# A change to a kernel

A Trainium2 kernel in raw Bass. Each change is traced through the code before it is run; then its result is given, and at the end why.

## The inputs

From the reference program:

~~~python
kernel_name = 'mk_macaron_d1_jaxref_r8_cc437e'
_drawn_inputs = setup_inputs
def setup_inputs(seed: int=0):
    np.random.seed(seed)
    _w = jnp.asarray
    def _L0_attn_setup():
        import jax, jax.numpy as jnp
        import numpy as np
        B, S, HID, NH, BS = (1, 256, 128, 16, 64)
        D = HID // NH
        THRESH = 0.01
        SCALE = D ** (-0.5)
        key = jax.random.key(seed)
        ks = jax.random.split(key, 5)
        wscale = 1.0 / np.sqrt(HID)
        x = jax.random.normal(ks[0], (B, S, HID), dtype=jnp.float32)
        wq = jax.random.normal(ks[1], (HID, HID), dtype=jnp.float32) * wscale
        wk = jax.random.normal(ks[2], (HID, HID), dtype=jnp.float32) * wscale
        wv = jax.random.normal(ks[3], (HID, HID), dtype=jnp.float32) * wscale
        wo = jax.random.normal(ks[4], (HID, HID), dtype=jnp.float32) * wscale
        return {'x': x, 'wq': wq, 'wk': wk, 'wv': wv, 'wo': wo}
    _L0_attn_in = _L0_attn_setup()
    def _L0_ffn_setup():
        import jax, jax.numpy as jnp
        import numpy as np
        TOPK = 4
        key = jax.random.key(seed)
        ks = jax.random.split(key, 9)
        B, T, D = (4, 256, 128)
        E, H = (32, 128)
        HS = H * TOPK
        s = lambda k, shape, fan: jax.random.normal(k, shape, dtype=jnp.float32) / np.sqrt(fan)
        return {'x': jax.random.normal(ks[0], (B, T, D), dtype=jnp.float32), 'router_w': s(ks[1], (E, D), D), 'router_bias': jnp.zeros((E,), dtype=jnp.float32), 'gate_w': s(ks[2], (E, H, D), D), 'up_w': s(ks[3], (E, H, D), D), 'down_w': s(ks[4], (E, D, H), H), 'sgate_w': s(ks[5], (HS, D), D), 'sup_w': s(ks[6], (HS, D), D), 'sdown_w': s(ks[7], (D, HS), HS)}
    _L0_ffn_in = _L0_ffn_setup()
    _d = {'L0_attn_x': _L0_attn_in['x'], 'L0_attn_wq': _L0_attn_in['wq'], 'L0_attn_wk': _L0_attn_in['wk'], 'L0_attn_wv': _L0_attn_in['wv'], 'L0_attn_wo': _L0_attn_in['wo'], 'L0_ffn_router_w': _L0_ffn_in['router_w'], 'L0_ffn_router_bias': _L0_ffn_in['router_bias'], 'L0_ffn_gate_w': _L0_ffn_in['gate_w'], 'L0_ffn_up_w': _L0_ffn_in['up_w'], 'L0_ffn_down_w': _L0_ffn_in['down_w'], 'L0_ffn_sgate_w': _L0_ffn_in['sgate_w'], 'L0_ffn_sup_w': _L0_ffn_in['sup_w'], 'L0_ffn_sdown_w': _L0_ffn_in['sdown_w']}
    _x0 = _d['L0_attn_x']
    _d['L0_attn_x'] = jax.random.normal(jax.random.fold_in(jax.random.key(seed), 1), (8, 512, 128), dtype=_x0.dtype)
    del _x0
    return _d
def setup_inputs(seed=0):
    import zlib
    import numpy as np
    out = dict(_drawn_inputs(seed))
    spreads = {'L0_ffn_router_bias': (0.0, 0.1)}
    factors = {}
    for name, (base, spread) in spreads.items():
        noise = np.random.default_rng([zlib.crc32(name.encode()), seed]).standard_normal(out[name].shape)
        drawn = base * np.exp(spread * noise) if base else spread * noise
        out[name] = jnp.asarray(drawn.astype(out[name].dtype))
    for name, factor in factors.items():
        out[name] = (out[name] * factor).astype(out[name].dtype)
    return out
~~~

## The kernel

This version passes the check below. Parts that the changes do not touch are left out, as marked.

~~~python
import concourse.bass as bass
from concourse import mybir
from contextlib import ExitStack
FP32 = mybir.dt.float32
BF16 = mybir.dt.bfloat16
U32 = mybir.dt.uint32
I32 = mybir.dt.int32
ALU = mybir.AluOpType
ACT = mybir.ActivationFunctionType
AX = mybir.AxisListType.X
P = 128
D = 128
NH, HD = 16, 8
# ... lines 14 to 18 left out
E, K, H, HS = 32, 4, 128, 512
# ... lines 20 to 23 left out
        self.engine, self.sem, self.n, self.off = engine, sem, 0, 0
# ... lines 25 to 41 left out
def build(nc, x, wqkv, wo, rw, rb, wgu, wd, sg, su, sd, out):
    T = x.shape[0]
    NB = T // 4
    CH = 2
    CT = T // CH
    TG = CT // 4
    BLK = (CT * P * K + E * (P - 1)) // P
# ... lines 49 to 51 left out
    with ctx:
        def sb(name, shape, dt=FP32):
            return ctx.enter_context(nc.sbuf_tensor(name, shape, dt))
        def sem(name):
            return ctx.enter_context(nc.semaphore(name))
# ... lines 57 to 61 left out
        X = sb("X", [P, T, D])
# ... lines 63 to 71 left out
        identf = sb("identf", [P, P])
# ... lines 73 to 85 left out
        arena_g = sb("arena_g", [P, CT * K * D])
        arena_n = sb("arena_n", [P, T * D])
        arena_o = sb("arena_o", [P, 2 * NH * 4 * 72])
        HC = CT // 2
        G0 = arena_g[:, :].rearrange("p (t k d) -> p t k d", t=CT, k=K)
        G1 = [m[:, 0:HC * K * D].rearrange("p (t k d) -> p t k d", t=HC, k=K) for m in (wd_s, arena_o)]
# ... lines 92 to 96 left out
        XNT = arena_n
        XN = arena_o[:, 0:T * D].rearrange("p (t d) -> p t d", t=T)
# ... lines 99 to 108 left out
        beside_xn = Carve(arena_o, T * D)
# ... lines 110 to 122 left out
        OH = beside_xn.take(K * E * CT // 2, BF16).rearrange("p (k e t) -> p k e t", k=K, e=E)
        OHP = work_g.take(K * E * CT).rearrange("p (k e t) -> p k e t", k=K, e=E)
# ... lines 125 to 127 left out
        topw = sb("topw", [P, CT, K])
        zsum = sb("zsum", [P, CT])
        wsum = sb("wsum", [P, CT])
        GW = [sb(f"GW{c}", [P, CT, K]) for c in range(CH)]
        posf = sb("posf", [P, K, CT])
        pack = sb("pack", [P, GR])
        pos = [sb(f"pos{c}", [P, K, CT], U32) for c in range(CH)]
# ... lines 135 to 154 left out
        qk_hi, qk_mid, qk_lo = ([in_g.take(256, BF16) for n in range(2)] for _ in range(3))
# ... lines 156 to 161 left out
        MN0, MN1, MX0, AL0, MX1, AL1, tmp = (in_n.take(512).rearrange("p (i h j) -> p i h j", i=4, h=NH) for _ in range(7))
# ... lines 163 to 181 left out
        def bank(n):
            return banks[:, n, :]
        s_x = [sem(f"s_x{c}") for c in range(CH)]
        s_w = sem("s_w")
        s_we = sem("s_we")
        s_zero = sem("s_zero")
        s_cst = sem("s_cst")
# ... lines 189 to 194 left out
        f_xn = sem("f_xn")
        f_tx = sem("f_tx")
        f_xnt = sem("f_xnt")
        f_log = sem("f_log")
# ... lines 199 to 205 left out
        f_pos = sem("f_pos")
        h_g = sem("h_g")
        h_s = sem("h_s")
        h_m = sem("h_m")
        h_y = sem("h_y")
        h_x = sem("h_x")
        e_scat = [sem(f"e_scat{c}") for c in range(CH)]
        e_xg = [sem(f"e_xg{s}") for s in range(2)]
        e_tx = sem("e_tx")
        e_xt = sem("e_xt")
        e_gu = sem("e_gu")
        e_s = sem("e_s")
        e_h = sem("e_h")
        e_th = sem("e_th")
        e_ht = sem("e_ht")
# ... lines 221 to 227 stand in the diff
        a_stat = sem("a_stat")
        a_sqrt = sem("a_sqrt")
        a_xa = sem("a_xa")
        a_tx = sem("a_tx")
        a_xt = sem("a_xt")
        a_qk = sem("a_qk")
        a_hi = sem("a_hi")
        a_rest = sem("a_rest")
        a_sum = sem("a_sum")
        a_parts = sem("a_parts")
        a_nat = sem("a_nat")
        a_natc = sem("a_natc")
        a_sd = sem("a_sd")
        a_kmd = sem("a_kmd")
        a_mb = sem("a_mb")
# ... lines 243 to 261 left out
        a_oc = sem("a_oc")
# ... lines 263 to 266 left out
        t_kr = sem("t_kr")
        t_w = sem("t_w")
        t_ao = sem("t_ao")
        t_at = sem("t_at")
        t_atc = sem("t_atc")
        t_op = sem("t_op")
        t_x = sem("t_x")
        s_out = sem("s_out")
        STK = 26 * 16
        AH = 4
        def steps():
            yield None, 0, [(-2, "P"), (-1, "AP"), (0, "BAP")]
            yield 2, 1, [(1, "TBAP"), (2, "TBAP")]
            yield None, 0, [(5, "TBAP"), (6, "TBA"), (7, "TB")]
# ... lines 281 to 286 stand in the diff
            for c in range(CH):
                sp.dma_start(X[:, c * CT:(c + 1) * CT, :], x[c * CT:(c + 1) * CT].rearrange("t p d -> p t d")).then_inc(s_x[c], 16)
            for dst, src in ((rw_s, rw), (rb_s, rb.rearrange("(a e) -> a e", a=1).to_broadcast([P, E])),
                             (sg_s, sg), (su_s, su), (wqkv_s, wqkv), (wo_s, wo)):
                sp.dma_start(dst[:, :], src).then_inc(s_w, 16)
            sp.dma_start(sd_s[:, :, :], sd).then_inc(s_w, 16)
            sp.wait_ge(s_zt, 1)
            for c in range(CH):
                for n in range(BLK // 16):
                    sp.dma_start(XS[c][n * 16 * P:(n + 1) * 16 * P, :].rearrange("(b p) d -> p b d", p=P),
                                 zero_t.rearrange("p (b d) -> p b d", d=D)).then_inc(s_zero, 16)
            sp.dma_start(wgu_s[:, :], wgu).then_inc(s_we, 16)
            sp.dma_start(wd_s[:, :], wd).then_inc(s_we, 16)
            def load_group(c, q, g, s):
                src = XS[c][bass.ds(g * 512, 512), :].rearrange("(b p) d -> p b d", p=P)
                sp.dma_start(XG[s][:, :, :], src).then_inc(e_xg[s], 16)
            def store_group(c, q, g, s):
                sp.wait_ge(e_yc, q * GR + g + 1)
                dst = YS[c][bass.ds(g * 512, 512), :].rearrange("(b p) d -> p b d", p=P)
                sp.dma_start(dst, YG[s][:, :, :]).then_inc(e_st[s], 16)
            def ffn(f):
                for c in range(CH):
                    q = CH * f + c
                    sp.wait_ge(e_scat[c], (f + 1) * CT * K * 16)
                    for s in range(2):
                        if q:
                            sp.wait_ge(e_tx, q * GR)
                        load_group(c, q, s, s)
                    def reload(i, s):
                        sp.wait_ge(e_tx, q * GR + 2 * i + s + 1)
# ... lines 317 to 320 left out
                    with sp.Fori(2, GR // 2 - 1) as i:
# ... lines 322 to 327 left out
            sp.wait_ge(e_yc, CH * GR)
            for s in range(2):
                for par in range(2):
                    dst = KS[s][64 * par + 48:64 * par + 56, :].rearrange("p (a n) -> p a n", n=512)
                    sp.dma_start(dst, key_block[:, :].unsqueeze(1).to_broadcast([8, 8, 512])).then_inc(a_cdma, 16)
                    dst = KS[s][64 * par + 56:64 * par + 59, :].rearrange("p (a n) -> p a n", n=512)
                    sp.dma_start(dst, ones_b[0:3, :].unsqueeze(1).to_broadcast([3, 8, 512])).then_inc(a_cdma, 16)
            def step(b, what):
                c, a = b.plus(2), b.plus(1)
                if "P" in what:
                    sp.wait_ge(a_parts, 2 * (c.index + 1))
                    for n in range(2):
                        for m, part in enumerate((qk_hi[n], qk_mid[n], qk_lo[n])):
                            sp.dma_start(qk_parts[c.slot][3 * n + m], part[:, :]).then_inc(a_dw, 16)
                if "A" in what:
                    sp.wait_ge(a_mtc, a.index + 1)
                    sp.dma_start(max_rows[a.slot], mrows[:, :]).then_inc(a_mw, 16)
                    sp.wait_ge(a_mw, 16 * (a.index + 1))
                    for par in range(2):
                        src = max_rows[a.slot].rearrange("(m h) n -> m h n", m=3)[:, par::2, :]
                        dst = QS[a.slot][64 * par + 56:64 * par + 59, :].rearrange("p (a n) -> p a n", n=512)
                        sp.dma_start(dst, src).then_inc(a_mr[a.slot], 16)
                if "P" in what:
                    sp.wait_ge(a_mbt, c.index + 1)
                    sp.dma_start(mask_rows[c.slot], mbt[:, :]).then_inc(a_dw, 16)
                    sp.wait_ge(a_dw, 7 * 16 * (c.index + 1))
                    if "B" in what:
                        sp.wait_ge(a_pv, NH * (b.index + 1))
                    for n, (stack, terms) in enumerate(((QS, (0, 0, 0, 1, 1, 2)), (KS, (0, 1, 2, 0, 1, 0)))):
                        for par in range(2):
                            for row, m in enumerate(terms):
# ... lines 359 to 361 left out
                                sp.dma_start(dst, src).then_inc(a_stk[c.slot], 16)
                    for par in range(2):
                        src = mask_rows[c.slot].rearrange("(h j) n -> j h n", j=8)[:, par::2, :]
                        dst = QS[c.slot][64 * par + 48:64 * par + 56, :].rearrange("p (a n) -> p a n", n=512)
                        sp.dma_start(dst, src).then_inc(a_stk[c.slot], 16)
            for rounds, _, part in steps():
                if rounds is None:
                    for k, what in part:
                        step(Batch(k), what)
                else:
                    with sp.Fori(0, rounds) as i:
                        for k, what in part:
                            step(Batch(k, i), what)
            sp.wait_ge(a_pv, NH * NB)
# ... lines 376 to 386 stand in the diff
            g = nc.gpsimd
            g.memset(zero_t, 0.0).then_inc(s_zt, 1)
            g.memset(eps_c[:, :], EPS)
            g.memset(ones_b[:, :], 1.0)
            g.memset(ones_f[:, :], 1.0)
            g.memset(identf[:, :], 0.0)
            g.memset(identb[:, :], 0.0)
            g.memset(block_diag[:, :, :], 0.0)
            g.memset(diag_sel[:, :, :], 0.0)
            g.memset(reset_e[:, :], 1.0)
            g.memset(pack[:, :], 0.0)
            ch.link(g.iota(iota_e[:, :], pattern=[[1, E]], base=0, channel_multiplier=0,
                           allow_small_or_imprecise_dtypes=True))
            g.iota(iota_p[:, :], pattern=[[0, 1]], base=0, channel_multiplier=1, allow_small_or_imprecise_dtypes=True)
# ... lines 401 to 407 left out
            for m in (identf, identb):
# ... lines 409 to 430 left out
            g.tensor_scalar(diag_bias[:, :, :], diag_sel[:, :, :], -1.0, BIG, ALU.add, ALU.mult).then_inc(s_cst, 1)
            def scatter(f, c):
# ... lines 433 to 435 left out
                    pool.wait_ge(s_zero, 16 * CH * (BLK // 16))
                if f:
                    pool.wait_ge(e_tx, CH * GR)
                for t in range(CT):
                    for k in range(K):
                        pool.indirect_dma_start(
                            XS[c], bass.IndirectOffsetOnAxis(ap=pos[c][:, k, t:t + 1], axis=0),
                            XN[:, c * CT + t, :], None).then_inc(e_scat[c], 16)
            def gather(f, c, tiles=range(CT)):
                q = CH * f + c
                if 0 in tiles:
                    for s in range(2):
                        pool.wait_ge(e_st[s], 16 * (q + 1) * (GR // 2))
                for t in tiles:
# ... lines 450 to 456 stand in the diff
            gather(0, 1, range(0, 4))
            pool.wait_ge(e_comb, CT)
            for s in range(2):
                last = g.memset(VA[s], 0.0)
            ch.link(last)
            for s in range(2):
                for half in range(2):
                    o = VA[s][:, :, :, 9 * half + 8:9 * half + 9].rearrange("p i h c -> p (i h) c")
                    last = g.tensor_scalar(o, ones_f[:, 0:4 * NH].unsqueeze(2), half_sel[:, half:half + 1], None, ALU.mult)
            ch.link(last)
            def values(b):
                pool.wait_ge(a_natc, 4 * (b.index + 1))
                pool.nop(nofuse=True)
                for i in range(4):
# ... lines 471 to 488 left out
            def step(b, what):
                a, c, t = b.plus(1), b.plus(2), b.plus(-1)
                if "T" in what:
                    weigh(t)
                if "A" in what:
                    if "T" in what:
# ... lines 495 to 503 left out
            for rounds, _, part in steps():
                if rounds is None:
                    for k, what in part:
                        step(Batch(k), what)
                else:
                    with pool.Fori(0, rounds) as i:
                        ch.enter(i, per)
                        for k, what in part:
                            step(Batch(k, i), what)
                        ch.leave(rounds)
            weigh(Batch(NB - 1))
            for c in range(CH):
                scatter(1, c)
            for c in range(CH):
                gather(1, c)
        @block.scalar
        def _(act):
# ... lines 521 to 535 stand in the diff
                        n = 4 * (CH * TG * f + g) + j
                        m = 4 * (g - c * TG) + j
                        act.wait_ge(h_g, n + 1)
                        if n >= 2:
                            act.wait_ge(h_m, n - 1)
# ... lines 541 to 546 stand in the diff
            def experts(f, c):
                q = CH * f + c
                def xt(g, s):
                    act.wait_ge(e_tx, q * GR + g + 1)
                    copy(XT[s][:, :], bank(4)).then_inc(e_xt, 1)
                def silu(g, s):
                    act.wait_ge(e_gu, q * GR + g + 1)
                    v = banks[:, 2 * s:2 * s + 2, :].rearrange("p a (b c) -> p (a b) c", c=256)
                    o = SG[s][:, :].rearrange("p (b c) -> p b c", b=4)
                    nc.scalar.activation(o, v[:, :, 0:128], ACT.Silu).then_inc(e_s, 1)
                def y(g, s):
                    act.wait_ge(e_y, q * GR + g + 1)
                    yg = YG[s][:, :, :].rearrange("p b d -> p (b d)")
                    copy(yg, bank(6 + s)).then_inc(e_yc, 1)
                def store_buffer(i, s):
# ... lines 562 to 581 left out
            def tail_copy(t, b0):
                act.wait_ge(t_at, t.index + 1)
                copy(AOT[:, :], b0).then_inc(t_atc, 1)
# ... lines 585 to 591 left out
            def take_ot(b, h, n):
# ... lines 593 to 595 left out
                copy(OT, bank(5)).then_inc(a_otc, 1)
            def take_o(b, h, n):
                act.wait_ge(a_ot, n + h + 1)
                o = O[b.slot][:, h, :, :, :].rearrange("p i (j a) c -> p (i j) (a c)", a=2)
                copy(o, bank(4).rearrange("p (m c) -> p m c", c=32)[:, :, 0:18]).then_inc(a_oc, 1)
            def step(b, what):
                a, c, t = b.plus(1), b.plus(2), b.plus(-1)
                n = NH * b.index
                if b.k == 0:
                    act.wait_ge(e_comb, CH * CT)
                for h in range(NH + 2):
                    if "B" in what:
                        if h >= 2:
                            take_ot(b, h - 2, n)
                        if h < NH:
                            probs(b, h, n)
                        if h >= 2:
                            take_o(b, h - 2, n)
                    if h == 0 and "P" in what:
                        act.wait_ge(a_stat, c.index + 1)
                        nc.scalar.activation(rstd[:, 0:4], mv[:, 0:4, 1], ACT.Sqrt, bias=eps_c[:, :]).then_inc(a_sqrt, 1)
                    if h == 8 and "P" in what:
                        act.wait_ge(a_tx, c.index + 1)
# ... lines 619 to 624 stand in the diff
                            if m == 0 and c.k >= 1:
                                act.wait_ge(a_dw, 7 * 16 * c.index)
                            copy(qk_hi[m][:, :], bank(m)).then_inc(a_hi, 1)
                    if h == 14 and "A" in what:
                        act.wait_ge(a_mt, a.index + 1)
                        nc.scalar.activation(mrows[:, :], bank(6).bitcast(BF16)[0:3 * NH, 0:512], ACT.Copy).then_inc(a_mtc, 1)
                        act.wait_ge(a_pd, a.index + 1)
                        mx = MX[a.slot].rearrange("p i h j -> p (i h j)")
                        nc.scalar.activation(mx, mx, ACT.Exp, scale=SCALE)
                        e = ediag[a.slot][:, :, :]
                        nc.scalar.activation(e, e, ACT.Exp, scale=SCALE).then_inc(a_pe, 1)
                    if h in (15, 16) and "P" in what:
                        for i in (2 * h - 30, 2 * h - 29):
                            act.wait_ge(a_nat, 4 * c.index + i + 1)
                            if i == 0 and c.k >= 1:
                                act.wait_ge(a_va, c.index)
                            nat = NAT[:, i, :, :, :].rearrange("p a h d -> p (a h d)")
                            copy(nat, bank(i % 2)[:, 0:384]).then_inc(a_natc, 1)
                    if h == 17 and "P" in what:
# ... lines 644 to 651 stand in the diff
            for rounds, _, part in steps():
                if rounds is None:
                    for k, what in part:
                        step(Batch(k), what)
                else:
                    with act.Fori(0, rounds) as i:
# ... lines 658 to 664 stand in the diff
        @block.vector
        def _(dve):
            v = nc.vector
            ch = Chain(dve, dch)
            def normalise(f, c):
                q = CH * f + c
                if f == 0:
                    dve.wait_ge(s_x[c], 16)
                    if c == 0:
                        dve.wait_ge(s_cst, 1)
                        dve.wait_ge(s_w, 7 * 16)
                for t in range(CT):
                    last = v.bn_stats(stats[:, t, :], X[:, c * CT + t, :])
                ch.link(last)
# ... lines 679 to 684 stand in the diff
                    for t in range(4 * n, 4 * n + 4):
# ... lines 686 to 691 stand in the diff
            def route(f, c):
                q = CH * f + c
                for t in range(CT):
                    last = v.max(top8[:, t, :], L[:, t, :])
                ch.link(last)
                yield
                for t in range(CT):
                    last = v.max_index(idx8[:, t, :], top8[:, t, :], L[:, t, :])
                ch.link(last)
                ch.link(v.tensor_copy(idxf[:, :, :], idx8[:, :, :]))
                yield
                v.tensor_tensor(L, L, top8[:, :, 0:1].to_broadcast([P, CT, E]), ALU.subtract).then_inc(f_lm, 1)
                v.tensor_tensor(OH[:, :, :, :],
                                iota_e[:, :].unsqueeze(1).unsqueeze(3).to_broadcast([P, K, E, CT]),
                                idxf[:, :, 0:K].rearrange("p t k -> p k t").unsqueeze(2).to_broadcast([P, K, E, CT]),
                                ALU.is_equal).then_inc(f_oh, 1)
                yield
# ... lines 709 to 713 left out
                yield
                for k in range(K):
                    last = v.tensor_tensor(OHP[:, k, :, :], OH[:, k, :, :], EX.rearrange("p t e -> p e t"), ALU.mult)
                ch.link(last)
                yield
# ... lines 719 to 723 left out
                ch.link(v.tensor_tensor(topw[:, :, :], topw[:, :, :],
                                        wsum[:, :].unsqueeze(2).to_broadcast([P, CT, K]), ALU.mult))
                ch.link(v.tensor_scalar(GW[c][:, :, :], topw[:, :, :], 0.5, None, ALU.mult))
                yield
# ... lines 728 to 739 left out
                yield
                v.tensor_tensor(place, bank(5), scan, ALU.add).then_inc(dch, 1)
                ch.n += 1
                dve.wait_ge(dch, ch.n)
                ch.link(v.tensor_tensor(place, place, tot, ALU.subtract))
                pl3 = place.rearrange("p (e t) -> p e t", e=E)
                ch.link(v.tensor_tensor(pl3, pl3, begin[:, :].unsqueeze(2).to_broadcast([P, E, CT]), ALU.add))
                for k in range(K):
                    last = v.tensor_tensor(OHP[:, k, :, :], OH[:, k, :, :], pl3, ALU.mult)
                ch.link(last)
                yield
                ch.link(v.tensor_reduce(posf[:, :, :], OHP[:, :, :, :].rearrange("p k e t -> p k t e"), AX, ALU.add))
                v.tensor_copy(pos[c][:, :, :], posf[:, :, :]).then_inc(f_pos, 1)
                yield
                dve.wait_ge(f_ebt, q + 1)
                v.tensor_copy(ids[c][:, :], bank(4)[0:1, 0:GR]).then_inc(f_ids, 1)
                yield
# ... lines 757 to 762 stand in the diff
                    dve.wait_ge(h_y, base + g + 1)
                    xg = X[:, 4 * g:4 * g + 4, :].rearrange("p t d -> p (t d)")
                    v.scalar_tensor_tensor(xg, bank(6), 0.5, xg, ALU.mult, ALU.add).then_inc(h_x, 1)
                for g in range(c * TG, (c + 1) * TG):
                    for j in range(4):
                        n = 4 * (base + g) + j
                        m = 4 * (g - c * TG) + j
                        dve.wait_ge(h_s, n + 1)
                        if j == 0 and g >= 2:
                            dve.wait_ge(h_y, base + g - 1)
                        v.tensor_tensor(SHT[g % 2][:, j, :], SH[j % 2][:, :], bank(2 + j % 2), ALU.mult).then_inc(h_m, 1)
                        if f == 1 and c == 0:
                            if m == LAST_TAIL["t1"]:
                                tail1(t)
                            if m == LAST_TAIL["t2"]:
                                tail2(t, bank(7))
                            if m == LAST_TAIL["t3"]:
                                tail3(t, bank(5))
                            for i in range(4):
                                if m == LAST_TAIL["t4"][i]:
                                    tail4(t, i)
                            if m == LAST_TAIL["t5"]:
                                tail5(t, bank(5))
# ... lines 786 to 791 stand in the diff
            def experts(f, c):
                q = CH * f + c
                def mul(g, s):
                    dve.wait_ge(e_s, q * GR + g + 1)
                    u = banks[:, 2 * s:2 * s + 2, :].rearrange("p a (b c) -> p (a b) c", c=256)
                    v.tensor_tensor(HG[s][:, :, :], SG[s][:, :].rearrange("p (b c) -> p b c", b=4), u[:, :, 128:256],
                                    ALU.mult).then_inc(e_h, 1)
                def ht(g, s):
                    dve.wait_ge(e_th, q * GR + g + 1)
                    v.tensor_copy(HT[s][:, :], bank(5)).then_inc(e_ht, 1)
                mul(0, 0)
                mul(1, 1)
                ht(0, 0)
                with dve.Fori(1, GR // 2) as i:
                    ht(2 * i - 1, 1)
                    mul(2 * i, 0)
                    ht(2 * i, 0)
                    mul(2 * i + 1, 1)
# ... lines 810 to 817 stand in the diff
                            last = v.scalar_tensor_tensor(xt, G[c][t][:, k, :], GW[c][:, t, k:k + 1], xt, ALU.mult, ALU.add)
                            if k == K - 1:
                                last.then_inc(e_comb, 1)
                        if k < K - 1:
                            ch.link(last)
            BJ = [P, 4, NH, 8]
            def tail1(t):
                o, s = O[t.slot], t.slot
                dve.wait_ge(a_oc, NH * (t.index + 1))
                dve.wait_ge(a_pe, t.index + 1)
                v.tensor_reduce(lsum[:, :, :], o[:, :, :, :, 8].rearrange("p h i j -> p i h j"), AX, ALU.add)
                ch.link(v.scalar_tensor_tensor(dcor[:, :, :], adiag[s][:, :, :], 1.0, ediag[s][:, :, :],
                                               ALU.subtract, ALU.mult))
                ch.link(v.tensor_tensor(lsum[:, :, :], lsum[:, :, :], dcor[:, :, :], ALU.subtract))
# ... lines 832 to 861 left out
            def tail5(t, b1):
                dve.wait_ge(t_op, t.index + 1)
                xg = X[:, bass.ds(4 * t.index, 4), :].rearrange("p t d -> p (t d)")
# ... lines 865 to 890 left out
            def normalise_rows(c):
                for j in range(4):
                    last = v.bn_stats(stats[:, j, :], X[:, bass.ds(4 * c.index + j, 1), :].rearrange("p a d -> p (a d)"))
# ... lines 894 to 900 left out
                for j in range(4):
                    last = v.tensor_scalar(xa[:, j, :], X[:, bass.ds(4 * c.index + j, 1), :].rearrange("p a d -> p (a d)"),
# ... lines 903 to 929 left out
            def step(b, what):
                a, c, t = b.plus(1), b.plus(2), b.plus(-1)
                if "T" in what:
                    tail1(t)
                if "P" in what:
                    normalise_rows(c)
                if "T" in what:
                    tail2(t, bank(6))
                    tail3(t, bank(7))
                for h in range(NH):
                    if "A" in what:
                        maxima(a, h)
                    if "T" in what:
                        if h in (3, 5, 7, 9):
# ... lines 944 to 955 stand in the diff
            combine(0, 0)
            dve.wait_ge(e_comb, CT)
            per = 2 * PER_DVE
            for rounds, _, part in steps():
                if rounds is None:
                    for k, what in part:
                        if k == 0:
                            combine(0, 1)
                            dve.wait_ge(e_comb, CH * CT)
                        step(Batch(k), what)
                else:
                    with dve.Fori(0, rounds) as i:
                        ch.enter(i, per)
                        for k, what in part:
# ... lines 970 to 976 stand in the diff
            combine(1, 0)
            combine(1, 1)
        @block.tensor
        def _(pe):
# ... lines 981 to 1006 stand in the diff
                    t = 4 * n + j
# ... lines 1008 to 1013 stand in the diff
                if c:
                    pe.wait_ge(f_pos, q)
                    pe.wait_ge(f_ids, q)
                for k in range(K):
                    mm(bank(5), tri[:, :], OH[:, k, :, :].rearrange("p e t -> p (e t)"), start=k == 0, stop=k == K - 1)
                for k in range(K):
                    last = mm(bank(4), ones_b[:, 0:P], OH[:, k, :, :].rearrange("p e t -> p (e t)"),
                              start=k == 0, stop=k == K - 1)
                last.then_inc(f_cnt, 1)
            def block_experts(f, c):
                pe.wait_ge(f_eb, CH * f + c + 1)
                mm(bank(4)[0:1, 0:GR], eblk[:, :], pack[:, :], start=True, stop=True).then_inc(f_ebt, 1)
            def shared(f, c):
                base = CH * TG * f
                t = Batch(NB - 1)
                def gate_up(g, j):
                    n = 4 * (base + g) + j
                    xn = XNT[:, g * 512:(g + 1) * 512]
                    if n >= 2:
                        pe.wait_ge(h_m, n - 1)
                    mm(bank(j % 2), sg_s[:, j * P:(j + 1) * P], xn, start=True, stop=True)
                    mm(bank(2 + j % 2), su_s[:, j * P:(j + 1) * P], xn, start=True, stop=True).then_inc(h_g, 1)
                    m = 4 * (g - c * TG) + j
                    if f == 1 and c == 0:
                        if m == LAST_TAIL["p"]:
                            pe.wait_ge(t_x, NB - 1)
                            tail_p(t, bank(7))
                        if m == LAST_TAIL["k"]:
                            tail_k(t, bank(5))
                        if m == LAST_TAIL["a"]:
# ... lines 1044 to 1049 stand in the diff
                        block_experts(f, c)
                def down(g):
                    pe.wait_ge(h_m, 4 * (base + g + 1))
                    if base + g:
                        pe.wait_ge(h_x, base + g)
                    for t in range(4):
                        for j in range(4):
                            last = mm(bank(6)[:, t * P:(t + 1) * P], SHT[g % 2][:, j, t * P:(t + 1) * P],
                                      sd_s[:, j, :], start=j == 0, stop=j == 3)
                    last.then_inc(h_y, 1)
                for g in range(c * TG, (c + 1) * TG):
                    gate_up(g, 0)
                    gate_up(g, 1)
                    if g > c * TG:
                        down(g - 1)
                    gate_up(g, 2)
                    gate_up(g, 3)
                down((c + 1) * TG - 1)
            def experts(f, c):
# ... lines 1069 to 1072 left out
                if c == 0:
                    pe.wait_ge(h_x, CH * TG * (f + 1))
                def first(g):
                    return q == 0 and isinstance(g, int) and g == 0
                def rows(g, i, s):
# ... lines 1078 to 1080 left out
                    for j in range(4):
                        last = tr(bank(4)[:, j * P:(j + 1) * P], XG[s][:, j, :], identf[:, :])
                    last.then_inc(e_tx, 1)
                def gate_up(g, s, four):
                    pe.wait_ge(e_xt, q * GR + g + 1)
                    for j in range(4):
                        o = bank(2 * s + j // 2)[:, 256 * (j % 2):256 * (j % 2) + 256]
                        which = (four >> (5 * j)) & (E - 1)
                        last = mm(o, XT[s][:, j * P:(j + 1) * P], wgu_s[:, bass.ds(which * (2 * H), 2 * H)],
                                  start=True, stop=True)
                    last.then_inc(e_gu, 1)
                def turn(g, s):
# ... lines 1093 to 1095 left out
                    for j in range(4):
                        last = tr(bank(5)[:, j * P:(j + 1) * P], HG[s][:, j, :], identf[:, :])
                    last.then_inc(e_th, 1)
                def down(g, s, four):
# ... lines 1100 to 1102 left out
                    for j in range(4):
                        which = (four >> (5 * j)) & (E - 1)
                        last = mm(bank(6 + s)[:, j * P:(j + 1) * P], HT[s][:, j * P:(j + 1) * P],
                                  wd_s[:, bass.ds(which * D, D)], start=True, stop=True)
                    last.then_inc(e_y, 1)
                def fetch(i):
                    for s in range(2):
                        if not isinstance(i, int) or i >= 1:
                            pe.reg_mov(packed_before[s], packed[s])
                        pe.reg_load(packed[s], ids[c][0:1, bass.ds(2 * i + s, 1)])
                def pair(i, first_pair=False, last_pair=False):
# ... lines 1114 to 1119 left out
                    if not first_pair:
                        turn(2 * i - 1, 1)
# ... lines 1122 to 1126 left out
                    turn(2 * i, 0)
# ... lines 1128 to 1140 left out
                turn(GR - 1, 1)
                down(GR - 2, 0, four[0])
                down(GR - 1, 1, four[1])
            def tail_p(t, b0):
                pe.wait_ge(t_pm, t.index + 1)
                for i in range(4):
                    m = MX[t.slot][:, i, :, :].rearrange("p h j -> p (h j)")
                    last = tr(b0[:, i * P:(i + 1) * P], m, identf[:, :])
# ... lines 1149 to 1154 left out
            def tail_a(t, b0):
                pe.wait_ge(t_ao, t.index + 1)
                for i in range(4):
                    o = AO[:, i, :, :].rearrange("p h d -> p (h d)")
                    last = tr(b0[:, i * P:(i + 1) * P], o, identf[:, :])
# ... lines 1160 to 1189 left out
            def turn_sums(b, h):
                pe.wait_ge(a_otc, NH * b.index + h + 1)
                if b.k >= 1 or h >= 1:
                    pe.wait_ge(a_oc, NH * b.index + h)
                for i in range(4):
                    last = tr(bank(4)[:, i * P:(i + 1) * P], OT[:, i * P:(i + 1) * P], identf[:, :])
                last.then_inc(a_ot, 1)
            def max_turn(a):
                pe.wait_ge(a_mp, a.index + 1)
                pe.nop(nofuse=True)
                for i in range(4):
                    m = mparts[:, i, :, :].rearrange("p m h -> p (m h)")
                    last = tr(bank(6).bitcast(BF16)[0:3 * NH, i * P:(i + 1) * P], m, identb[:, :])
                last.then_inc(a_mt, 1)
            def turn_rows(c, t):
# ... lines 1205 to 1207 left out
                for j in range(4):
                    last = tr(bank(7)[:, j * P:(j + 1) * P], xa[:, j, :], identf[:, :])
# ... lines 1210 to 1232 left out
            def step(b, what):
# ... lines 1234 to 1237 left out
                for h in range(NH + 2):
# ... lines 1239 to 1255 left out
                    if "T" in what:
# ... lines 1257 to 1261 left out
                            tail_a(t, bank(6))
                        if h == 11:
                            tail_o(t, bank(7))
                    if "P" in what:
                        if h == 8:
                            turn_rows(c, t if "T" in what else None)
                        if h == 13:
                            project(c, a if "A" in what else None)
                        if h in (15, 16):
                            project_rows(c, 2 * h - 30)
                            project_rows(c, 2 * h - 29)
                        if h == 16:
                            block_scores(c)
                        if h == 17:
# ... lines 1276 to 1283 stand in the diff
            pe.wait_ge(e_yc, CH * GR)
            for rounds, _, part in steps():
                if rounds is None:
                    for k, what in part:
                        step(Batch(k), what)
                else:
# ... lines 1290 to 1297 stand in the diff
PER_DVE = 22
def kernel(**inputs):
    import numpy as np
    import concourse.bacc as bacc
    from concourse.bass_utils import run_bass_kernel_spmd
    def lay(a):
        return np.ascontiguousarray(a)
    g = {k.replace("L0_", ""): np.asarray(v) for k, v in inputs.items()}
    arrays = {
        "x": lay(g["attn_x"].reshape(-1, P, D)),
        "wqkv": lay(np.concatenate([g["attn_wq"].T, g["attn_wk"].T, g["attn_wv"].T], axis=1)),
        "wo": lay(g["attn_wo"].T),
        "rw": lay(g["ffn_router_w"].T),
        "rb": lay(g["ffn_router_bias"]),
        "wgu": lay(np.concatenate([g["ffn_gate_w"].transpose(2, 0, 1), g["ffn_up_w"].transpose(2, 0, 1)],
                                  axis=2).reshape(D, E * 2 * H)),
        "wd": lay(g["ffn_down_w"].transpose(2, 0, 1).reshape(H, E * D)),
        "sg": lay(g["ffn_sgate_w"].T),
        "su": lay(g["ffn_sup_w"].T),
        "sd": lay(g["ffn_sdown_w"].T.reshape(4, P, D).transpose(1, 0, 2)),
# ... lines 1318 to 1325 left out
~~~

## The check

Each version is built for the chip and then run in the instruction-level simulator with its race detector on. The run must end, and the outputs must be finite and agree with the reference within bounds. A version can fail by a data race, a semaphore race, a deadlock, NaN or inf, wrong values, a read of memory that it has not written, or a refusal by the build. The simulator fills memory that was never written with NaN and refuses most reads of bytes that still belong to an earlier tile. The race detector takes semaphore waits and drains, with what follows from them, as order. Queue order serves between TensorE's matmuls and transposes, except in the row-tile case below; on another engine it does not order a compute instruction's write after an earlier compute instruction's read, whatever the distance. It also counts as data races, when nothing orders them, two engines on one PSUM bank and 32-partition quadrant, reads included; two matmuls from different row tiles of one tiling mode into one bank and quadrant; and two Pool instructions in which different Q7 cores both read or both write the same 16 partitions, the cores being counted from each operand's start partition. A wait on an engine's compute instruction covers its earlier compute instructions. Most reads of SBUF or PSUM bytes last written under another tensor's name are refused, padding included.

## Change 1, to the kernel above

~~~diff
--- before.py
+++ after.py
@@ -221,7 +221,7 @@
         e_y = sem("e_y")
         e_yc = sem("e_yc")
         e_st = [sem(f"e_st{s}") for s in range(2)]
-        e_gat = [sem(f"e_gat{c}") for c in range(CH)]
+        e_gat = [[sem(f"e_gat{c}_{n}") for n in range(TG)] for c in range(CH)]
         e_comb = sem("e_comb")
         a_va = sem("a_va")
         a_cdma = sem("a_cdma")
@@ -281,6 +281,7 @@
         LAST_TAIL = {"t1": 0, "p": 1, "t2": 1, "k": 2, "t3": 2, "t4": (3, 4, 4, 5), "a": 6, "o": 7, "t5": 8}
         def piece_slot(f, c, k):
             return 9 + k // 2 if f == 1 and c == 0 else k
+        READY = {"stat": 11, "sqrt": 12, "turn": (14, 14, 15, 15)}
         block = ctx.enter_context(nc.Block())
         @block.sync
         def _(sp):
@@ -376,11 +377,10 @@
             sp.dma_start(wgu_s[:, :], wgu).then_inc(s_we, 16)
             sp.dma_start(wd_s[:, :], wd).then_inc(s_we, 16)
             ffn(1)
-            for c in range(CH):
-                sp.wait_ge(e_comb, (CH + c + 1) * CT)
-                sp.dma_start(out[c * CT:(c + 1) * CT].rearrange("t p d -> p t d"),
-                             X[:, c * CT:(c + 1) * CT, :]).then_inc(s_out, 16)
-            sp.wait_ge(s_out, 16 * CH)
+            for t in range(0, T, 4):
+                sp.wait_ge(e_comb, CH * CT + t + 4)
+                sp.dma_start(out[t:t + 4].rearrange("t p d -> p t d"), X[:, t:t + 4, :]).then_inc(s_out, 16)
+            sp.wait_ge(s_out, 16 * (T // 4))
         @block.gpsimd
         def _(pool):
             ch = Chain(pool, pch)
@@ -450,7 +450,7 @@
                     for k in range(K):
                         pool.indirect_dma_start(
                             G[c][t][:, k, :], None, YS[c],
-                            bass.IndirectOffsetOnAxis(ap=pos[c][:, k, t:t + 1], axis=0)).then_inc(e_gat[c], 16)
+                            bass.IndirectOffsetOnAxis(ap=pos[c][:, k, t:t + 1], axis=0)).then_inc(e_gat[c][t // 4], 16)
             scatter(0, 0)
             scatter(0, 1)
             gather(0, 0)
@@ -521,15 +521,15 @@
             ch = Chain(act, ach)
             def copy(dst, src):
                 return nc.scalar.activation(dst, src, ACT.Copy)
-            def normalise(f, c):
+            def root(f, c):
                 q = CH * f + c
                 act.wait_ge(f_stat, q + 1)
                 if q == 0:
                     act.wait_ge(s_cst, 1)
                 nc.scalar.activation(rstd[:, :], mv[:, :, 1], ACT.Sqrt, bias=eps_c[:, :]).then_inc(f_sqrt, 1)
-                for n in range(TG):
-                    act.wait_ge(f_tx, q * TG + n + 1)
-                    copy(XNT[:, (c * TG + n) * 512:(c * TG + n + 1) * 512], bank(4 + n % 2)).then_inc(f_xnt, 1)
+            def take_rows(f, c, n, b):
+                act.wait_ge(f_tx, (CH * f + c) * TG + n + 1)
+                copy(XNT[:, (c * TG + n) * 512:(c * TG + n + 1) * 512], b).then_inc(f_xnt, 1)
             def shared(f, c):
                 for g in range(c * TG, (c + 1) * TG):
                     for j in range(4):
@@ -541,6 +541,11 @@
                         nc.scalar.activation(SH[j % 2][:, :], bank(j % 2), ACT.Silu).then_inc(h_s, 1)
                         if f == 1 and c == 0 and m == LAST_TAIL["a"]:
                             tail_copy(Batch(NB - 1), bank(7))
+                        if c == 0 and m == READY["sqrt"]:
+                            root(f, 1)
+                        for n in range(TG):
+                            if c == 0 and m == READY["turn"][n]:
+                                take_rows(f, 1, n, bank(4 + n % 2))
                         if m == piece_slot(f, c, 3):
                             act.wait_ge(f_lm, CH * f + c + 1)
                             nc.scalar.activation(EX, L, ACT.Exp).then_inc(f_ex, 1)
@@ -619,6 +624,11 @@
                         copy(xaT[:, :], bank(7)).then_inc(a_xt, 1)
                     if h == 10 and "T" in what:
                         tail_copy(t, bank(6))
+                    if b.k == NB - 1:
+                        if h == 11:
+                            root(1, 0)
+                        if 12 <= h < 12 + TG:
+                            take_rows(1, 0, h - 12, bank(h % 2))
                     if h == 13 and "P" in what:
                         for m in range(2):
                             act.wait_ge(a_qk, 2 * c.index + m + 1)
@@ -644,8 +654,10 @@
                         act.wait_ge(a_mn, c.index + 1)
                         mn = MN[c.slot].rearrange("p i h j -> p (i h j)")
                         copy(mn, bank(1)).then_inc(a_mnc, 1)
+            root(0, 0)
+            for n in range(TG):
+                take_rows(0, 0, n, bank(4 + n % 2))
             for c in range(CH):
-                normalise(0, c)
                 shared(0, c)
             experts(0, 0)
             experts(0, 1)
@@ -658,7 +670,6 @@
                         for k, what in part:
                             step(Batch(k, i), what)
             for c in range(CH):
-                normalise(1, c)
                 shared(1, c)
             experts(1, 0)
             experts(1, 1)
@@ -679,6 +690,7 @@
                 for t in range(CT):
                     last = v.bn_aggr(mv[:, t, :], stats[:, t, :])
                 last.then_inc(f_stat, 1)
+                yield
                 dve.wait_ge(f_sqrt, q + 1)
                 ch.link(v.reciprocal(rstd[:, :], rstd[:, :]))
                 for n in range(TG):
@@ -686,6 +698,9 @@
                         last = v.tensor_scalar(XN[:, c * CT + t, :], X[:, c * CT + t, :], mv[:, t, 0:1],
                                                rstd[:, t:t + 1], ALU.subtract, ALU.mult)
                     last.then_inc(f_xn, 1)
+                    yield
+            def take_logits(f, c):
+                q = CH * f + c
                 dve.wait_ge(f_log, q + 1)
                 ch.link(v.tensor_tensor(L, bank(6 + c).rearrange("p (t e) -> p t e", t=CT),
                                         rb_s[:, :].unsqueeze(1).to_broadcast([P, CT, E]), ALU.add))
@@ -757,6 +772,7 @@
             def shared(f, c):
                 base = CH * TG * f
                 pieces = route(f, c)
+                ready = normalise(f, 1)
                 done = 0
                 t = Batch(NB - 1)
                 def finish(g):
@@ -786,6 +802,11 @@
                         while done < PIECES and piece_slot(f, c, done) == m:
                             next(pieces)
                             done += 1
+                        if c == 0 and m == READY["stat"]:
+                            next(ready)
+                        for i in range(TG):
+                            if c == 0 and m == READY["turn"][i]:
+                                next(ready)
                     if g > c * TG:
                         finish(g - 1)
                 finish((c + 1) * TG - 1)
@@ -810,8 +831,8 @@
                 ht(GR - 1, 1)
             def combine(f, c):
                 q = CH * f + c
-                dve.wait_ge(e_gat[c], (f + 1) * CT * K * 16)
                 for t0 in range(0, CT, 4):
+                    dve.wait_ge(e_gat[c][t0 // 4], (f + 1) * 4 * K * 16)
                     for k in range(K):
                         for t in range(t0, t0 + 4):
                             xt = X[:, c * CT + t, :]
@@ -944,12 +965,17 @@
                             tail4(t, (h - 3) // 2)
                 if "T" in what:
                     tail5(t, bank(7))
+                if b.k == NB - 1:
+                    for _ in normalise(1, 0):
+                        pass
                 if "A" in what:
                     rows(a)
                 if "P" in what:
                     prepare(c)
+            for _ in normalise(0, 0):
+                pass
             for c in range(CH):
-                normalise(0, c)
+                take_logits(0, c)
                 shared(0, c)
             experts(0, 0)
             experts(0, 1)
@@ -970,7 +996,7 @@
                             step(Batch(k, i), what)
                         ch.leave(rounds)
             for c in range(CH):
-                normalise(1, c)
+                take_logits(1, c)
                 shared(1, c)
             experts(1, 0)
             experts(1, 1)
@@ -981,26 +1007,17 @@
             mm, tr = nc.tensor.matmul, nc.tensor.transpose
             packed = [pe.alloc_register(f"packed{s}") for s in range(2)]
             packed_before = [pe.alloc_register(f"packed_before{s}") for s in range(2)]
-            def normalise(f, c):
+            def turn_xn(f, c, n, b):
                 q = CH * f + c
-                if q == 0:
-                    pe.wait_ge(s_cst, 1)
-                    pe.wait_ge(s_w, 7 * 16)
-                if f == 1 and c == 0:
-                    pe.wait_ge(a_oc, NH * NB)
-                if c:
+                pe.wait_ge(f_xn, q * TG + n + 1)
+                if c and n == 0:
                     pe.wait_ge(f_pos, q)
                     pe.wait_ge(f_ids, q)
-                for n in range(TG):
-                    pe.wait_ge(f_xn, q * TG + n + 1)
-                    if n >= 2 or c:
-                        pe.wait_ge(f_xnt, q * TG + n - 1)
-                    for j in range(4):
-                        last = tr(bank(4 + n % 2)[:, j * P:(j + 1) * P], XN[:, c * CT + 4 * n + j, :], identf[:, :])
-                    last.then_inc(f_tx, 1)
-                    if n >= 1:
-                        logits(q, c, n - 1)
-                logits(q, c, TG - 1).then_inc(f_log, 1)
+                if n >= 2:
+                    pe.wait_ge(f_xnt, q * TG + n - 1)
+                for j in range(4):
+                    last = tr(b[:, j * P:(j + 1) * P], XN[:, c * CT + 4 * n + j, :], identf[:, :])
+                last.then_inc(f_tx, 1)
             def logits(q, c, n):
                 pe.wait_ge(f_xnt, q * TG + n + 1)
                 for j in range(4):
@@ -1008,6 +1025,10 @@
                     last = mm(bank(6 + c)[:, t * E:(t + 1) * E], XNT[:, (c * CT + t) * P:(c * CT + t + 1) * P],
                               rw_s[:, :], start=True, stop=True)
                 return last
+            def all_logits(f, c):
+                for n in range(TG):
+                    last = logits(CH * f + c, c, n)
+                last.then_inc(f_log, 1)
             def counts(f, c):
                 q = CH * f + c
                 pe.wait_ge(f_oh, q + 1)
@@ -1044,6 +1065,9 @@
                             tail_a(t, bank(7))
                         if m == LAST_TAIL["o"]:
                             tail_o(t, bank(5))
+                    for n in range(TG):
+                        if c == 0 and m == READY["turn"][n]:
+                            turn_xn(f, 1, n, bank(4 + n % 2))
                     if m == piece_slot(f, c, 4):
                         counts(f, c)
                     if m == piece_slot(f, c, 8):
@@ -1276,8 +1300,14 @@
                             turn_mask(c)
                     if h == 14 and "A" in what:
                         max_turn(a)
+                    if b.k == NB - 1 and 12 <= h < 12 + TG:
+                        turn_xn(1, 0, h - 12, bank(h % 2))
+            pe.wait_ge(s_cst, 1)
+            pe.wait_ge(s_w, 7 * 16)
+            for n in range(TG):
+                turn_xn(0, 0, n, bank(4 + n % 2))
             for c in range(CH):
-                normalise(0, c)
+                all_logits(0, c)
                 shared(0, c)
             experts(0, 0)
             experts(0, 1)
@@ -1290,8 +1320,9 @@
                     with pe.Fori(0, rounds) as i:
                         for k, what in part:
                             step(Batch(k, i), what)
+            pe.wait_ge(a_oc, NH * NB)
             for c in range(CH):
-                normalise(1, c)
+                all_logits(1, c)
                 shared(1, c)
             experts(1, 0)
             experts(1, 1)
~~~

### Trace

1. The diff, hunk by hunk:
 - `e_gat` becomes `[c][n]`, four semaphores per half.
 - `READY` sets slots 11, 12, (14,14,15,15).
 - SP stores `out` in groups of four tiles, on `e_comb` and `s_out`.
 - Gathers increment `e_gat[c][t // 4]`.
 - ACT `normalise` splits into `root` (`rstd`, `f_stat`, `f_sqrt`) and `take_rows` (`XNT`, `f_tx`, `f_xnt`), placed in `shared(f,0)` and in step 7.
 - DVE `normalise` becomes a generator; `take_logits` holds `f_log`, `L`, bank 6+c. `combine` waits per group.
 - PE gets `turn_xn` (banks 4/5, or 0/1 in step 7) and `all_logits`; the `a_oc` wait moves in front of `all_logits(1,0)`.

2. Sizes. x is 8·512 rows, so T=32, NB=8, CT=16, TG=4. `steps()` ends with (7,"TB"). Loop batches have k 1 and 2, so `b.k == NB - 1` holds only in the static step 7.

3. Gathers. Each (c,n) gets 4·4 DMAs of 16, which is 256 per f, and the wait is `(f + 1) * 4 * K * 16` = 256, then 512. The full 256 (or 512) needs every DMA of that group, so partial completions cannot meet it. The old wait of 1024 proves that all 64 gathers of half 1 are issued, though some of their calls are in lines left out. The second round starts after the first was waited for. Counts agree.

4. Output. The last k of each tile increments `e_comb`; f=0 leaves 32. For t=0 the wait is 36, tiles 0–3; for t=16 it is 52; for t=28 it is 64. DVE finishes groups in that order, and a wait covers earlier DVE work. `s_out` receives 8·16=128, and the last wait is 128. The slices of `X` are disjoint from those DVE still writes.

5. Generator. `normalise` yields once after `f_stat` and once per n: five yields. `shared(f,0)` calls `next` once at m=11, twice at 14, twice at 15: five calls, each inside a yield, so no StopIteration. With c=1 the object is never advanced. The inner `for n` loops overwrite `n` in ACT and PE only after its last use in that trip.

6. Can slots 11–15 deadlock? DVE at m=11 needs `h_s`, then gives `f_stat`. ACT at m=12 runs `root`. PE at m=14 first issues its matmuls with `h_g`, then waits `f_xn`; DVE at m=14 needs only `h_s` from that `h_g`, plus `f_sqrt` from m=12. For n=2, PE waits `f_xnt` ≥ q·4+1, given by ACT at m=14. At m=15 the same cycle runs again after `h_g`. `down(2)` precedes `gate_up(3,2)`. The chain moves.

7. Banks 4/5 there. DVE reads bank 5 for `place` before `f_pos`, and bank 4 for `ids` at `f_ids`. `turn_xn` waits for both at value q before n=0 (1 for f=0, 3 for f=1). The visible route yields put ids at piece 9: slot 9 for f=0, 9+4=13 for f=1, both before 14. Last-tail uses of bank 5 end with `t5` at m=8, on DVE before the later `f_xn`. ACT's earlier reads of 4/5 at f=0 were waited for in `logits`. No bank overlap.

8. State reused by (f,1): could `mv`, `stats` or `rstd` be overwritten under a reader? `stats` readers in (f,0) precede `f_stat`, then `f_sqrt` was awaited. `mv` and `rstd` readers precede many `ch.link` waits in route and the bn_stats link. ACT writes `rstd` only after `f_stat` ≥ q+1, an increment later than those reads. For f=1, `X` tiles 28–31 are written by `tail5` at m=8; the Trainium skill's VectorE page says DRAIN alone does not secure such a read. The linked `v.max` of piece 0 at m=9 lies between, so bn_stats at m=11 is ordered.

9. Step 7 progress. DVE finishes tail 6 and then stats; `tail5` needs `t_op` from PE `tail_o` at h=11. ACT reaches `root(1,0)` at h=11 after `take_ot(9)`, `probs(11)` and `take_o(9)`, so PE can reach `tail_o` on the printed order. DVE then gives `f_xn` 9..12. PE at h=12 turns n=0 after its B work; ACT takes it after `take_o(10)`. The last turn is h=15, below 18. Some PE lines of B are left out, but the consumers printed need only head h−2 or current scores. No cycle shows.

10. Step 7 banks. P and A work use banks 0/1 beside B in ordinary steps (`copy(qk_hi...)`, `NAT`, `mn`), and neither runs in step 7. Their earlier DVE and ACT readers precede the tail whose end leads to `f_xn`. For n=2, `f_xnt` ≥ 9 frees bank 0; n=3 waits 10. `all_logits(1,0)` waits `f_xnt` through 12 before `gate_up` writes banks 0/1. Bank 6 logits follow tail 6's reads, which precede `f_xn`. Banks 2/3 are covered by the moved `a_oc` wait of 128.

11. XN aliasing. XN(1,0) occupies `arena_o` columns 0..2047, while batch 7 is still writing O. Each O slot needs 16·4·72=4608 columns, and the arena holds exactly two. Batch 7 is odd, so with slots laid out in order its slot starts at 4608; the O definition is left out. Slot 0 held batch 6, whose tail precedes `normalise(1,0)` on DVE with links. XN(1,1) ends at 4095, also below 4608. `OH` at 4096..5119 does reach slot 1, but is written only at m≥9, after t5.

12. XNT aliasing. Columns 0..2047 are MN0, MN1, MX0, AL0. Tail 6 uses MX0 and AL0; PE `tail_p` and DVE precede `f_tx`. Does the pending tail 7 need MN1? In steps where P runs, `MN[c.slot]` with c=b+2 is rewritten in the same slot before the tail of b, so a tail cannot depend on MN. Tail 7 uses MX1 and AL1 at 2048..3071, overwritten only at m≥14. The body of `weigh` is left out; DVE's tail follows it.

13. `L`. ACT's EX read is at m=3 or 10, before its `root(f,1)` at 12; `take_logits(f,1)` comes after. `take_logits(1,0)` still follows `f_log`, which follows `a_oc`. `rb_s` is covered by the `s_w` wait in `normalise(0,0)`; PE keeps its own `s_w` and `s_cst` waits. `down` reuses bank 6 only after `h_m`, later than DVE's logits read.

14. Weighing. No fault follows from the printed lines. The riskiest new access is XN/XNT of (1,0) over attention buffers in step 7. The slot parity of batch 7 and the order tail 6 → `f_xn` → `f_tx` close it; the unseen O layout and `weigh` leave some doubt, towards a data race. The forecast is a pass.

Verdict before the run: it passes the check (chance of passing: 85 in 100).

### Result

The version passed the check.

## Why change 1 passed

A near version deadlocked:

~~~text
DeadlockException: Deadlock detected!
simulate(): machine quiescent with 18 timeline(s) still parked — deadlock:
  core 0 I-11434: parked on SemWait { wait: SyncWait { sync_type: semaphore, id: 125, ant_name: Some("h_s"), wait_mode: sem_ge_imm, wait_value: Some(46), wait_reg: None }, receive_overhead_ns: 7 }
  core 0 I-1907: parked on SemWait { wait: SyncWait { sync_type: semaphore, id: 123, ant_name: Some("f_pos"), wait_mode: sem_ge_imm, wait_value: Some(3), wait_reg: None }, receive_overhead_ns: 8 }
[cut]
~~~

From that version to this one:

~~~diff
--- before.py
+++ after.py
@@ -282,5 +282,5 @@
         def piece_slot(f, c, k):
             return 9 + k // 2 if f == 1 and c == 0 else k
-        READY = {"stat": 11, "sqrt": 12, "xn": 12, "turn": (12, 13, 14, 15)}
+        READY = {"stat": 11, "sqrt": 12, "turn": (14, 14, 15, 15)}
         block = ctx.enter_context(nc.Block())
         @block.sync
~~~

The easiest break is the circular wait between PE, ACT and DVE inside `shared(1, 0)`. `turn_xn` waits for `f_pos` at `q` before its first turn, and q = 2·1 + 1 = 3. DVE gives that third increment in route piece 8, and `piece_slot` puts it at slot 9 + 8//2 = 13.

`READY = {"stat": 11, "sqrt": 12, "turn": (14, 14, 15, 15)}` starts the turns at 14. By then PE has issued the gate and up matmuls and `block_experts` of slot 13, so ACT can give `h_s` and DVE can finish pieces 8 and 9.

The near version began at slot 12. By its program order PE parks there at `f_pos` ≥ 3. The message prints a wait with that value but does not name its engine, and the Pool scatter of round 1, whose waits are partly left out, may wait for the same value. DVE at slot 13 computes n = 4·(8 + 3) + 1 = 45 and waits for `h_s` ≥ 46, the other printed wait. That needs the `h_g` of slot 13, which PE issues only after its turn. ACT is likely parked at `f_tx` in slot 12; the printed message does not show it. With f = 0, `f_pos` comes in slot 8, so that round could pass.

The rule comes from the code's waits and each engine's program order.

On a chip. No chip run of this version is shown, and a pass in the simulator leaves that open.

The trace in hindsight. The forecast was right. Steps 6 and 7 decided it: step 7 puts the last route piece at slot 13 "both before 14", and step 6 follows the chain through slots 14 and 15. Recounted: five yields against five `next` calls, 256 and 512 for `e_gat`, 36, 52 and 64 for `e_comb`, and `f_xnt` ≥ 9 and 10. Step 7 used slot 13 for bank safety and did not say that an earlier turn would close a cycle. Steps 9, 11 and 12 rested on left-out lines: the PE part of B, the O layout, and the placement of `MN0` to `AL1` in `arena_n` with `weigh`. The pass settles those doubts for the simulator's check only.

To carry over. When a wait is moved into a software-pipelined loop, find the slot in which each awaited increment is produced, for every round with its own slot table. Check that the waiting engine has already issued everything which that slot's producer needs.
